# A change to a kernel

A Trainium2 kernel in raw Bass for eight cores. Each change is traced through the code before it is run; then its result is given, and at the end why.

## The inputs

From the reference program:

~~~python
kernel_name = 'mk_audio_tower_d1_tok_audfeat256_r4_fd2af5'
~~~

The reference program's inputs, by name, type and shape, before any split over the cores:

~~~text
x: float32 [32, 750, 64]
L0_tok_w: float32 [5, 1, 64]
L0_tok_b: float32 [64]
L0_tok_gamma: float32 [64]
L0_tok_beta: float32 [64]
L0_tok_alpha: float32 [64]
L0_attn_f_in_w: float32 [256, 64]
L0_attn_f_conv_w: float32 [128, 4]
L0_attn_f_conv_b: float32 [128]
L0_attn_f_xproj_w: float32 [48, 128]
L0_attn_f_dt_w: float32 [128, 16]
L0_attn_f_dt_b: float32 [128]
L0_attn_f_A_log: float32 [128, 16]
L0_attn_f_D: float32 [128]
L0_attn_f_out_w: float32 [64, 128]
L0_attn_b_in_w: float32 [256, 64]
L0_attn_b_conv_w: float32 [128, 4]
L0_attn_b_conv_b: float32 [128]
L0_attn_b_xproj_w: float32 [48, 128]
L0_attn_b_dt_w: float32 [128, 16]
L0_attn_b_dt_b: float32 [128]
L0_attn_b_A_log: float32 [128, 16]
L0_attn_b_D: float32 [128]
L0_attn_b_out_w: float32 [64, 128]
L0_ffn_gate_w: float32 [64, 8]
L0_ffn_gate_b: float32 [8]
L0_ffn_W1: float32 [8, 64, 128]
L0_ffn_b1: float32 [8, 128]
L0_ffn_W2: float32 [8, 128, 64]
L0_ffn_b2: float32 [8, 64]
~~~

## The kernel

This version passes the check below. Parts that the changes do not touch are left out, as marked.

~~~python
from contextlib import ExitStack
import concourse.bass as bass
from concourse import mybir
ALU = mybir.AluOpType
ACT = mybir.ActivationFunctionType
AX = mybir.AxisListType
F32 = mybir.dt.float32
P = 128
CORES = 8
ALL_CLIPS, TOKENS, CH = 32, 375, 64
CLIPS = ALL_CLIPS // CORES
PAIRS = CLIPS // 2
T = TOKENS
TAPS = 5
DIN, NSTATE, RANK, CTAPS = 128, 16, 16, 4
PAD = CTAPS - 1
SHIFT = CTAPS // 2
TP = T + SHIFT
ND, NN = 32, 4
DG, NG = DIN // ND, NSTATE // NN
UNITS = 2 * CLIPS
RING = 4
STEPS = UNITS * DG
EXPERTS, HID = 8, 128
CHUNKS, CT = 3, 125
ST_SLOTS = 6
PAIR, EPAIRS = 2, EXPERTS // 2
AHEAD, DEC_SLOTS = 4, 5
FIRST_TAP, LATER_TAPS = (1, 0, 1), ((0, 1, 0), (2, 1, 1), (3, 0, 2), (4, 1, 2))
LOG_MARGIN = 2.0 ** -23
HALF_ROOT = 0.5 ** 0.5
NATURAL, SILU, GELU = "natural_log_exp_and_others", "silu_and_others", "gelu_and_others"
COLS = {}
for _name, _n in (("tok_w", TAPS), ("tok_b", 1), ("gamma", 1), ("beta", 1), ("alpha", 1), ("conv_b", 2), ("dt_b", 2),
                  ("D", 2), ("a_log", 2 * DG * NG), ("b1", EXPERTS), ("eps_clip", 1), ("eps_ln", 1), ("one", 1), ("minus_margin", 1)):
    COLS[_name] = (sum(n for _, n in COLS.values()), _n)
NCOLS = sum(n for _, n in COLS.values())
SHAPES = {
# ... lines 39 to 44 left out
GROUPS = ((0, 1), (1, 1), (2, 2), (4, 2), (6, 2))
AWAITED = 2
GROUP_OF = {first + i: m for m, (first, count) in enumerate(GROUPS) for i in range(count)}
def hid(c, first, last):
    return [("hid", c, e) for e in range(first, last)]
def warm(first, last):
    return [("warm", i) for i in range(first, last)]
BEFORE = {
    'pe': [('warm', 0), ('warm', 1), ('warm', 2), ('wdt',), ('warm', 3), ('warm', 4), ('warm', 5), ('warm', 6), ('warm', 7),
        ('warm', 8), ('mean', 0), ('warm', 9), ('gvar', 0), ('warm', 10), ('warm', 11), ('warm', 12), ('warm', 13),
        ('warm', 14), ('cen', 0), ('cen', 1), ('warm', 15), ('warm', 16), ('var', 0), ('var', 1), ('x', 0), ('x', 1),
        ('x', 2), ('x', 3), ('dt', 0), ('bc', 0), ('dt', 1), ('bc', 1), ('du', 0), ('du', 1), ('mean', 1), ('gvar', 1),
        ('spread', 0), ('warm', 17), ('spread', 1), ('warm', 18), ('spread', 2), ('dt', 2), ('warm', 19), ('warm', 20),
        ('warm', 21), ('spread', 3), ('dt', 3), ('warm', 22)],
    'act': [('conv', 0), ('wdt',), ('conv', 1), ('gvar', 0), ('cen', 0), ('cen', 1), ('var', 0), ('var', 1), ('x', 0),
        ('x', 1), ('x', 2), ('x', 3), ('dt', 0), ('softplus', 0), ('dt', 1), ('softplus', 1), ('gvar', 1), ('half wo',),
        ('spread', 0), ('spread', 1), ('spread', 2), ('dt', 2), ('spread', 3), ('dt', 3), ('cen', 2), ('cen', 3),
        ('softplus', 2), ('bc', 2)],
    'pool': [('series', 2), ('excess', 2)],
    'dve': [('conv', 0), ('mean', 0), ('prelu', 0), ('un', 0), ('un', 1), ('conv', 1), ('bc', 0), ('delta', 0), ('du', 0),
        ('delta', 1), ('bc', 1), ('mean', 1)],
}
BESIDE = {
    'pe': {
        1: [('cen', 2), ('bc', 2), ('cen', 3), ('warm', 24), ('var', 2), ('warm', 25), ('bc', 3)],
        3: [('warm', 23), ('var', 3)],
        5: [('z', 0), ('z', 1), ('z', 2)],
        6: [('sum', 0), ('z', 3), ('x', 4), ('x', 5), ('z', 4)],
        7: [('x', 6), ('x', 7), ('z', 5), ('z', 6), ('z', 7)],
        9: [('sum', 1)],
        10: [('dt', 4), ('dt', 5), ('bc', 4), ('bc', 5), ('out', 0)],
        12: [('ecen', 0), ('dt', 6), ('evar', 0)],
        13: [('dt', 7), ('sum', 2), ('bc', 6)],
        15: [('logit', 0)],
        17: [('bc', 7), ('hid', 0, 0), ('sum', 3)],
# ... lines 80 to 85 left out
        24: [('cwt', 0), ('hid', 1, 1), ('sum', 5), ('base', 0), ('hid', 1, 2)],
        26: [('hid', 1, 3), ('hid', 1, 4), ('hid', 1, 5), ('hid', 1, 6), ('out', 2)],
        27: [('hid', 1, 7), ('ecen', 2), ('exp', 1, 0)],
        29: [('sum', 6), ('cwt', 1), ('evar', 2), ('exp', 1, 1), ('exp', 1, 2), ('exp', 1, 3), ('logit', 2)],
        31: [('hid', 2, 0), ('hid', 2, 1), ('base', 1), ('hid', 2, 2), ('hid', 2, 3), ('hid', 2, 4), ('hid', 2, 5),
            ('hid', 2, 6), ('exp', 2, 0), ('exp', 2, 1), ('late warm', 0), ('hid', 2, 7), ('late warm', 1), ('sum', 7),
            ('cwt', 2), ('out', 3), ('late warm', 2), ('ecen', 3), ('exp', 2, 2), ('evar', 3), ('late warm', 3),
            ('exp', 2, 3), ('late base', 2), ('logit', 3), ('hid', 3, 0), ('hid', 3, 1), ('hid', 3, 2), ('hid', 3, 3),
            ('last exp', 0), ('late warm', 4), ('hid', 3, 4), ('hid', 3, 5), ('last exp', 1), ('hid', 3, 6), ('hid', 3, 7),
            ('last exp', 2), ('cwt', 3), ('last exp', 3), ('late base', 3), ('late warm', 5)],
    },
    'act': {
        0: [('relu', 2)],
        1: [('var', 2), ('bc', 3)],
        3: [('var', 3), ('z', 0), ('z', 1), ('z', 2)],
        4: [('z', 3), ('x', 4), ('x', 5), ('z', 4), ('x', 6), ('x', 7), ('z', 5), ('z', 6), ('z', 7)],
        6: [('dt', 4), ('dt', 5), ('bc', 4), ('softplus', 3), ('bc', 5)],
        7: [('add', 0)],
        10: [('ecen', 0), ('relu', 3), ('dt', 6), ('dt', 7), ('evar', 0)],
# ... lines 105 to 116 left out
    'dve': {
# ... lines 118 to 126 left out
        (22, 1): [('prod', 0, 0)],
        (22, 2): [('eun', 1)],
        (22, 3): [('prod', 0, 1), ('gate', 4)],
        (23, 1): [('prod', 0, 2)],
        (24, 0): [('prod', 0, 3)],
        (25, 3): [('result', 0)],
        (26, 0): [('gate', 5)],
        (29, 0): [('prod', 1, 0)],
        (29, 2): [('eun', 2)],
        (30, 0): [('prod', 1, 1), ('prod', 1, 2)],
        (30, 1): [('gate', 6), ('prod', 1, 3)],
        (31, 0): [('result', 1)],
        (31, 2): [('gating', 2)],
    },
    'pool': {
        0: [('total', 2)],
        3: [('du', 2)],
        10: [('series', 3), ('excess', 3), ('total', 3)],
        13: [('du', 3), ('series', 4), ('excess', 4)],
        15: [('total', 4)],
# ... lines 147 to 152 left out
AFTER = {
    'dve': [('prod', 2, 0), ('prod', 2, 1), ('gate', 7), ('prod', 2, 2), ('eun', 3), ('prod', 2, 3), ('gating', 3),
        ('result', 2), ('prod', 3, 0), ('prod', 3, 1), ('last sum', 0), ('prod', 3, 2), ('last sum', 1), ('last sum', 2),
        ('prod', 3, 3), ('last sum', 3), ('last sum', 4), ('last sum', 5)],
}
GATING_AT = {0: (68, 85), 1: (93, 111), 2: (121, 150)}
LAST_SUMS = 6
GATING_OPS = 16
GATING_EARLY = 13
BELOW_ALL = 3e38
JOB_KINDS = {"mean", "gvar", "cen", "var", "wdt", "x", "z", "dt", "bc", "spread", "out", "ecen", "evar", "logit", "cwt", "hid",
             "exp", "base"}
ORDER = BEFORE["pe"] + [e for s in range(STEPS) for e in BESIDE["pe"].get(s, [])] + AFTER.get("pe", [])
NUMBER = {job: i for i, job in enumerate(e for e in ORDER if e[0] in JOB_KINDS)}
def clip_and_direction(n):
    return divmod(n, 2)
def layouts(np, i):
    f = np.float32
    both = lambda a: np.concatenate([a, a], axis=0)
    arrays = {"x": i["x"].reshape(PAIRS, 2, TOKENS, 2, CH).transpose(0, 1, 4, 3, 2).reshape(PAIRS, P, 2, TOKENS)}
    cols = np.zeros((P, NCOLS), f)
    def put(name, value, k=0):
        value = np.asarray(value).reshape(P, -1)
        at = COLS[name][0] + k
        cols[:, at:at + value.shape[1]] = value
# ... lines 178 to 222 left out
    sum_n = np.zeros((P, ND), f)
    sum_n[row, d_of] = 1
# ... lines 225 to 231 left out
def build(nc, d, out, bc_dram, dl_dram):
    with ExitStack() as ctx:
        def sb(name, shape):
            return ctx.enter_context(nc.sbuf_tensor(name, shape, F32))
        def ps(name, shape):
            return ctx.enter_context(nc.psum_tensor(name, shape, F32))
        def sem(name):
            return ctx.enter_context(nc.semaphore(name))
# ... lines 240 to 248 left out
        skip = sb("skip", [P, 2, P])
        wdt = sb("wdt", [P, 2, DIN])
        decay = sb("decay", [P, 2, 2 * DG * NG])
        cen, sq, rstd = (sb(n, [P, 2, TP]) for n in ("cen", "sq", "rstd"))
        un = sb("un", [P, CLIPS, T + 2 * PAD])
        xs, sz = (sb(n, [P, UNITS, T]) for n in ("xs", "sz"))
        delta = sb("delta", [P, 2, T])
        du = sb("du", [P, RING, T])
        bc = sb("bc", [2 * NSTATE, 2, T])
# ... lines 258 to 261 left out
        states = sb("states", [P, ST_SLOTS, NG, T])
        yz = sb("yz", [P, 2, T])
        eun = sb("eun", [P, T])
        hidden = sb("hidden", [P, EXPERTS, T])
        logits, probs, candidate, second_choice = (
            sb(n, [CT, CHUNKS, EXPERTS]) for n in ("logits", "probs", "candidate", "second_choice"))
        weight = sb("weight", [CT, CLIPS, CHUNKS, EXPERTS])
        weight_t = sb("weight_t", [CHUNKS * EXPERTS, CT])
        prod = x_or_prod[0:CT].rearrange("p (e c n) -> p e c n", e=EXPERTS, c=CHUNKS)
        result = sb("result", [CT, 2, CHUNKS, CH])
        negative = eun
        ps_du = ps("ps_du", [P, 2, 512])
        ps_y = ps("ps_y", [P, 512])
        ps_b = ps("ps_b", [P, 3 * 512])
        ps_job = ps("ps_job", [P, 2, 512])
        spare = ps_b[0:CT, NG * T:NG * T + CHUNKS + EXPERTS + CHUNKS * EXPERTS]
        of_token = spare[:, 0:CHUNKS]
        rank = spare[:, CHUNKS:CHUNKS + EXPERTS].unsqueeze(1).to_broadcast([CT, CHUNKS, EXPERTS])
        first_choice = spare[:, CHUNKS + EXPERTS:].rearrange("p (c e) -> p c e", c=CHUNKS)
        loaded = {n: sem("in_" + n) for n in SHAPES}
        x_in = [sem(f"x_in{q}") for q in range(PAIRS)]
        x_zeroed = sem("x_zeroed")
        pads_zeroed = sem("pads_zeroed")
        weighted_last = sem("weighted_last")
        tap_added = [sem(f"tap_added{q}") for q in range(PAIRS)]
        stat_step = sem("stat_step")
        deviation_step = sem("deviation_step")
        clip_std_ready = sem("clip_std_ready")
        prelu_step = sem("prelu_step")
        prelu_done = sem("prelu_done")
        pool_weights = sem("pool_weights")
        act_decay = sem("act_decay")
        job_ready = sem("job_ready")
        job_taken = [sem("job_taken0"), sem("job_taken1")]
        sq_ready = sem("sq_ready")
        log_var_made = sem("log_var_made")
        rstd_ready = sem("rstd_ready")
        abs_ready = sem("abs_ready")
        exp_ready = sem("exp_ready")
        hsq_ready = sem("hsq_ready")
        log_made = sem("log_made")
        half_ready = sem("half_ready")
        series_ready = sem("series_ready")
# ... lines 305 to 310 left out
        du_ready = sem("du_ready")
        d_in = [sem("d_in0"), sem("d_in1")]
        b_in0 = sem("b_in0")
        bc_in = [sem("bc_in0"), sem("bc_in1")]
        du_rep = sem("du_rep")
        decay_ready = sem("decay_ready")
        drive_ready = sem("drive_ready")
        state_ready = sem("state_ready")
        weighted = sem("weighted")
        summed = sem("summed")
        gated = sem("gated")
        wo_halved = sem("wo_halved")
        esq_ready = sem("esq_ready")
        elog_var_made = sem("elog_var_made")
        erstd_ready = sem("erstd_ready")
        last_exp = sem("last_exp")
        last_weighed = sem("last_weighed")
        late_base = sem("late_base")
        late_result = sem("late_result")
        last_summed = sem("last_summed")
        gathered = sem("gathered")
        gating = sem("gating")
        exps_ready = sem("exps_ready")
        rank_placed = sem("rank_placed")
        stored = [sem("stored0"), sem("stored1")]
        def col(name, k=0):
            at = COLS[name][0] + k
            return w["cols"][:, at:at + 1]
        def bank(job):
            return ps_job[:, NUMBER[job] % 2]
        def late_bank(n):
            return ps_du[:, 0] if n == CLIPS - 2 else ps_y
        def wait_base(eng, n):
            if n < CLIPS - 2:
                wait_job(eng, ("base", n))
            else:
                eng.wait_ge(late_base, n - (CLIPS - 3))
        def wait_result(eng, n):
            if n < CLIPS - 2:
                wait_taken(eng, ("base", n))
            else:
                eng.wait_ge(late_result, 1)
        def wait_job(eng, job):
            eng.wait_ge(job_ready, NUMBER[job] + 1)
        def taken(job):
            return job_taken[NUMBER[job] % 2]
        def wait_taken(eng, job):
            eng.wait_ge(taken(job), NUMBER[job] // 2 + 1)
        def wait(eng, semaphore, count):
            if count > 0:
                eng.wait_ge(semaphore, count)
        def wait_loaded(eng, *names):
            for name in names:
                eng.wait_ge(loaded[name], 16)
        def wait_xs(eng, n):
            wait_taken(eng, ("x", n))
        def ring(m):
            first, count = GROUPS[m]
            return slice(first % RING, first % RING + count)
        def pieces(m):
            first, count = GROUPS[m]
            return slice(first % 2, first % 2 + count)
        def seg(r):
            return slice(1, T) if r == 0 else slice(0, T - 1)
        block = ctx.enter_context(nc.Block())
        @block.sync
        def _(sp):
            def load(name):
                sp.dma_start(w[name][:], d[name]).then_inc(loaded[name], 16)
            def write_bc(m):
                first, count = GROUPS[m]
                for n in range(first, first + count):
                    wait_taken(sp, ("bc", n))
                sp.dma_start(bc_dram[:, first:first + count], bc[:, pieces(m)]).then_inc(bc_out, 16)
            def write_delta(m):
                first, count = GROUPS[m]
                sp.wait_ge(dl_ready, m + 1)
                sp.dma_start(dl_dram[:, first:first + count], delta[:, pieces(m)]).then_inc(dl_out, 16)
            def read_delta(n):
                sp.wait_ge(dl_out, 16 * (GROUP_OF[n] + 1))
                wait(sp, decay_ready, DG * (n - 2))
                for k in range(NN):
                    sp.dma_start(drep[ND * k:ND * k + ND, n % 2], dl_dram[:, n].rearrange("(g d) t -> d g t", g=DG))\
                      .then_inc(d_in[n % 2], 16)
            def read_bc(n):
                sp.wait_ge(bc_out, 16 * (GROUP_OF[n] + 1))
                wait(sp, drive_ready, 2 * DG * (n - 1))
                wait(sp, weighted, DG * (n - 1))
                for parts, done in ((slice(0, 1), b_in0), (slice(1, 2), bc_in[0])) if n == 0 else ((slice(0, 2), bc_in[n % 2]),):
                    for k in range(NN):
                        src = bc_dram[NSTATE * parts.start + k:NSTATE * parts.stop:NN, n].unsqueeze(0)
                        sp.dma_start(bcrep[ND * k:ND * k + ND, n % 2, parts].rearrange("p a b t -> p (a b) t"),
                                     src.to_broadcast([ND, src.shape[1], T])).then_inc(done, 16)
            sp.dma_start(x[:, 0, :, 1:T + 1], d["x"][0]).then_inc(x_in[0], 16)
            for name in ("average", "wx", "conv_rep", "xdt", "dtw", "wbc", "ident"):
# ... lines 406 to 428 left out
            for at in range(2):
                sp.wait_ge(stored[at], 16 * (CLIPS // 2))
        @block.tensor
        def _(pe):
            def mm(*args, **kw):
                return pe.matmul(*args, skip_group_check=True, **kw)
            def run(products, ready):
                for i, (o, weight, moving) in enumerate(products):
                    m = mm(o, weight, moving, start=(i == 0), stop=(i == len(products) - 1))
                m.then_inc(ready, 1)
            def job(entry):
                kind = entry[0]
                n = entry[1] if len(entry) > 1 else 0
                if kind == "du":
                    replicate_du(n)
                    return
                if kind == "sum":
                    sum_states(n)
                    return
                if kind == "late warm":
                    pe.wait_ge(drive_ready, 2 * STEPS)
                    mm(ps_du[:, 1, 0:P], w["average"][:], w["average"][:], start=True, stop=True)
                    return
                if kind == "warm":
                    wait_loaded(pe, "average")
                    mm(ps_y[:, T:T + P], w["average"][:], w["average"][:], start=True, stop=True)
                    return
                if kind in ("late base", "last exp"):
                    last_clip(entry)
                    return
                to = bank(entry)
                if kind == "mean":
                    pe.wait_ge(stat_step, 2 * n + 2)
                    wait_loaded(pe, "average")
                    products = [(to[:, 0:1], w["average"][:], mean_var[:, n, 0:1])]
                elif kind == "gvar":
# ... lines 465 to 477 left out
                elif kind == "x":
                    c, r = clip_and_direction(n)
                    wait_taken(pe, ("var", c))
                    pe.wait_ge(pads_zeroed, 1)
                    pe.wait_ge(pool_weights, 2)
# ... lines 483 to 515 left out
                                 w["ident"][0:CT, 0:CT])]
                elif kind == "hid":
                    e = entry[2]
                    wait_taken(pe, ("evar", n))
                    wait_loaded(pe, "w1")
                    products = [(to[:, 0:T], w["w1"][:, e], eun[:])]
                elif kind == "exp":
                    wait_pair(n, entry[2])
                    products = None
                else:
                    wait_loaded(pe, "b2")
                    wait_taken(pe, ("cwt", n))
                    products = None
                wait(pe, taken(entry), NUMBER[entry] // 2)
                if products is not None:
                    run(products, job_ready)
                elif kind == "out":
                    rows = slice(CH * (n % 2), CH * (n % 2) + CH)
                    mm(to[rows, 0:T], w["ident"][rows, rows], h[rows, n // 2], start=True, stop=False)
                    pe.wait_ge(wo_halved, 1)
                    for r in range(2):
                        pe.wait_ge(gated, 2 * n + r + 1)
                        m = mm(to[rows, 0:T], w["wo"][:, r], yz[:, r], start=False, stop=(r == 1))
                    m.then_inc(job_ready, 1)
                elif kind == "cen":
                    for copy in range(2):
                        rows = slice(CH * copy, CH * copy + CH)
                        m = mm(to[rows, 0:TP], w["twin"][:, n % 2, rows], h_padded[:, n // 2, SHIFT * copy:SHIFT * copy + TP],
                               start=True, stop=True)
                    m.then_inc(job_ready, 1)
                elif kind == "wdt":
                    for r in range(2):
                        m = mm(to[:, DIN * r:DIN * r + DIN], w["xdt"][:, r], w["dtw"][:, r], start=True, stop=True)
                    m.then_inc(job_ready, 1)
                elif kind == "logit":
                    for ch in range(CHUNKS):
                        m = mm(to[0:CT, EXPERTS * ch:EXPERTS * ch + EXPERTS], eun[:, ch:T:CHUNKS], w["gate_w"][:],
                               start=True, stop=True)
                    m.then_inc(job_ready, 1)
                elif kind == "exp":
                    pair_outputs(to, entry[2]).then_inc(job_ready, 1)
                else:
                    start_base(to, n).then_inc(job_ready, 1)
            def wait_pair(n, pair):
                for e in range(PAIR * pair, PAIR * pair + PAIR):
                    wait_taken(pe, ("hid", n, e))
                wait_loaded(pe, "w2")
            def pair_outputs(to, pair):
                for i in range(PAIR):
                    for ch in range(CHUNKS):
                        at = (i * CHUNKS + ch) * CH
                        m = mm(to[0:CT, at:at + CH], hidden[:, PAIR * pair + i, ch:T:CHUNKS], w["w2"][:, PAIR * pair + i],
                               start=True, stop=True)
                return m
            def start_base(to, n):
                rows = slice(CH * (n % 2), CH * (n % 2) + CH)
                mm(to[0:CT, 0:CHUNKS * CH], weight_t[:], w["b2"][:], start=True, stop=False)
                for ch in range(CHUNKS):
                    m = mm(to[0:CT, CH * ch:CH * ch + CH], h[rows, n // 2, ch:T:CHUNKS], w["ident"][rows, rows],
                           start=False, stop=(ch == CHUNKS - 1))
                return m
            def last_clip(entry):
                n = CLIPS - 1
                if entry[0] == "last exp":
                    pair = entry[1]
                    wait_pair(n, pair)
                    if pair == 2:
                        pe.wait_ge(gating, GATING_OPS * (n + 1))
                    if pair >= 3:
                        pe.wait_ge(last_weighed, pair - 2)
                    pair_outputs(ps_b[:, 512 * (pair % 3):512 * (pair % 3) + 512], pair).then_inc(last_exp, 1)
                else:
                    n = entry[1]
                    wait_loaded(pe, "b2")
                    wait_taken(pe, ("cwt", n))
                    pe.wait_ge(drive_ready, 2 * STEPS)
                    start_base(late_bank(n), n).then_inc(late_base, 1)
            def replicate_du(step):
                n, g = divmod(step, DG)
                if step == 0:
                    wait_loaded(pe, "sel_d")
                pe.wait_ge(du_ready, GROUP_OF[n] + 1)
                wait(pe, drive_ready, 2 * (step - 1))
                mm(ps_du[:, step % 2, 0:T], w["sel_d"][:, g], du[:, n % RING], start=True, stop=True).then_inc(du_rep, 1)
            def sum_states(n):
                wait(pe, gated, n)
                mm(ps_y[:, 0:T], skip[:, n % 2], xs[:, n], start=True, stop=False)
                if n == UNITS - 1:
                    pe.wait_ge(weighted_last, 1)
                pe.wait_ge(weighted, DG * n + DG)
                for k in range(NG):
                    for g in range(DG):
                        m = mm(ps_y[ND * g:ND * g + ND, 0:T], w["sum_n"][:], states[:, (DG * n + g) % ST_SLOTS, k],
                               start=False, stop=(k == NG - 1))
                m.then_inc(summed, DG)
            for entry in BEFORE["pe"]:
                job(entry)
            wait_loaded(pe, "sum_n")
            pe.wait_ge(pool_weights, 4)
            for step in range(STEPS):
                if 0 < step < STEPS - 1:
                    replicate_du(step + 1)
                for entry in BESIDE["pe"].get(step, []):
                    job(entry)
# ... lines 620 to 622 left out
        def _(act):
            loaded_table = [None]
            def table(name):
                if loaded_table[0] != name:
                    act.preload_act_table_set(name)
                    loaded_table[0] = name
            def take(job, to, func=ACT.Copy, **kw):
                wait_job(act, job)
                rows, columns = to.shape
                act.activation(to, bank(job)[0:rows, 0:columns], func, **kw).then_inc(taken(job), 1)
            def beside(entry):
                kind = entry[0]
# ... lines 635 to 647 left out
                elif kind == "gvar":
                    table(NATURAL)
                    wait_job(act, entry)
                    act.activation(log_var[:, n:n + 1], bank(entry)[:, 0:1], ACT.Ln, bias=col("eps_clip")).then_inc(taken(entry), 1)
                    wait_taken(act, entry)
                    act.activation(scale[:, n:n + 1], log_var[:, n:n + 1], ACT.Exp, scale=-0.5).then_inc(clip_std_ready, 1)
                elif kind == "wdt":
                    wait_job(act, entry)
                    act.activation(wdt[:].rearrange("p a b -> p (a b)"), bank(entry)[:, 0:2 * DIN], ACT.Copy)\
                       .then_inc(taken(entry), 1)
                elif kind == "cen":
                    wait_job(act, entry)
                    if n > 1:
                        wait_taken(act, ("var", n - 2))
                    act.activation(sq[:, n % 2], bank(entry)[:, 0:TP], ACT.Square).then_inc(sq_ready, 1)
                    take(entry, cen[:, n % 2])
                elif kind == "var":
# ... lines 665 to 670 left out
                elif kind == "dt":
                    wait_job(act, entry)
                    wait(act, dl_ready, GROUP_OF[n] if GROUP_OF[n] >= AWAITED else 0)
                    act.activation(exp_part[:, n % 2], bank(entry)[:, 0:T], ACT.Abs, bias=col("dt_b", n % 2)).then_inc(abs_ready, 1)
                    if GROUP_OF[n] >= AWAITED:
                        take(entry, positive_part[:, n % 2], ACT.Relu, bias=col("dt_b", n % 2))
# ... lines 677 to 744 left out
            def decays(step):
                n, g = divmod(step, DG)
                r = n % 2
                act.wait_ge(d_in[n % 2], 16 * NN * (n // 2 + n % 2))
                wait(act, state_ready, 2 * (step - DEC_SLOTS + 1))
                table(NATURAL)
                for k in range(NG):
                    at = (r * DG + g) * NG + k
                    ins = act.activation(dec[:, step % DEC_SLOTS, k * T + 1:k * T + T], drep[:, n % 2, g, seg(r)], ACT.Exp,
                                         scale=decay[:, 1, at:at + 1])
                ins.then_inc(decay_ready, 1)
# ... lines 756 to 771 left out
        def _(v):
            def beside(entry):
# ... lines 774 to 794 left out
                elif kind == "prelu":
                    one = slice(n, n + 1)
                    v.wait_ge(clip_std_ready, n + 1)
                    wait_taken(v, ("mean", n))
                    v.tensor_scalar(scale[:, one], scale[:, one], col("gamma"), None, ALU.mult).then_inc(prelu_step, 1)
                    v.wait_ge(prelu_step, 4 * n + 1)
                    v.scalar_tensor_tensor(shift[:, one], clip_mean[:, one], scale[:, one], col("beta"), ALU.mult, ALU.subtract)\
# ... lines 802 to 805 left out
                    v.wait_ge(prelu_step, 4 * n + 3)
                    v.tensor_scalar(negative[:], h[:, n], 0.0, col("alpha"), ALU.min, ALU.mult).then_inc(prelu_step, 1)
                    v.wait_ge(prelu_step, 4 * n + 4)
                    v.scalar_tensor_tensor(h[:, n], h[:, n], 0.0, negative[:], ALU.max, ALU.add).then_inc(prelu_done, 1)
                elif kind == "un":
                    v.wait_ge(rstd_ready, n + 1)
                    v.tensor_tensor(un[:, n, PAD - SHIFT:PAD + T], cen[:, n % 2], bank(("var", n))[:, 0:TP], ALU.mult)\
                     .then_inc(taken(("var", n)), 1)
                elif kind == "delta":
                    at = pieces(n)
                    v.wait_ge(abs_ready, n + 1)
                    v.tensor_scalar(positive_part[:, at], bank(("dt", n))[:, 0:T].unsqueeze(1), col("dt_b", n), 0.0, ALU.add, ALU.max)\
                     .then_inc(taken(("dt", n)), 1)
                    v.wait_ge(exp_ready, n + 1)
                    v.tensor_scalar(series[:, at], exp_part[:, at], -0.5, 1.0, ALU.mult, ALU.add).then_inc(half_ready, 1)
                    v.wait_ge(half_ready, n + 1)
                    v.tensor_tensor(series[:, at], exp_part[:, at], series[:, at], ALU.mult).then_inc(series_ready, 1)
                    v.wait_ge(log_made, n + 1)
                    v.wait_ge(series_ready, n + 1)
# ... lines 825 to 828 left out
                elif kind == "du":
                    wait_xs(v, n)
                    v.wait_ge(dl_ready, n + 1)
                    v.tensor_tensor(du[:, ring(n)], delta[:, pieces(n)], xs[:, n:n + 1], ALU.mult).then_inc(du_ready, 1)
                elif kind == "bc":
                    wait_job(v, entry)
                    v.tensor_copy(bc[:, n % 2], bank(entry)[0:2 * NSTATE, 0:T]).then_inc(taken(entry), 1)
                elif kind == "eun":
                    v.wait_ge(erstd_ready, n + 1)
                    if n:
                        wait_job(v, ("hid", n - 1, EXPERTS - 1))
                    v.tensor_tensor(eun[:], cen[:, 0, 0:T], bank(("evar", n))[:, 0:T], ALU.mult).then_inc(taken(("evar", n)), 1)
                elif kind == "prod":
                    pair = entry[2]
                    if n < CLIPS - 1:
                        job = ("exp", n, pair)
                        wait_job(v, job)
                        outputs = bank(job)
                    else:
# ... lines 848 to 853 left out
                    ins = v.tensor_tensor(prod[:, experts],
                                          outputs[0:CT, 0:PAIR * CHUNKS * CH].rearrange("p (e c n) -> p e c n", e=PAIR, c=CHUNKS),
                                          weight[:, n, :, experts].rearrange("p c e -> p e c").unsqueeze(3)
                                          .to_broadcast([CT, PAIR, CHUNKS, CH]), ALU.mult)
                    ins.then_inc(taken(job) if n < CLIPS - 1 else last_weighed, 1)
                elif kind == "result":
                    wait_base(v, n)
                    v.wait_ge(gathered, 3 * n + 3)
                    wait(v, stored[n % 2], 16 * (n // 2))
                    early = n < CLIPS - 2
                    v.tensor_tensor(result[:, n % 2], token_rows(bank(("base", n)) if early else late_bank(n)), prod[:, 0], ALU.add)\
                     .then_inc(taken(("base", n)) if early else late_result, 1)
                elif kind == "last sum":
                    to = result[:, (CLIPS - 1) % 2]
                    if n == 3:
                        wait_base(v, CLIPS - 1)
                        wait(v, stored[(CLIPS - 1) % 2], 16 * ((CLIPS - 1) // 2))
                    v.wait_ge(last_weighed, min(n + 2, EPAIRS) if n < 2 else EPAIRS - 1 if n < 4 else EPAIRS)
                    wait(v, last_summed, n)
                    o, a, b = ((prod[:, 0:2], prod[:, 0:2], prod[:, 2:4]), (prod[:, 0:2], prod[:, 0:2], prod[:, 4:6]),
                               (prod[:, 0], prod[:, 0], prod[:, 1]), (to, token_rows(ps_y), prod[:, 0]),
                               (to, to, prod[:, 6]), (to, to, prod[:, 7]))[n]
                    v.tensor_tensor(o, a, b, ALU.add).then_inc(last_summed, 1)
                elif kind == "gate":
                    gate(n)
                elif kind == "gating":
                    for i in range(next_op[n], GATING_OPS + 1):
                        gating_op(n, i)
            def token_rows(tile):
                return tile[0:CT, 0:CHUNKS * CH].rearrange("p (c n) -> p c n", c=CHUNKS)
            next_op = [0] * CLIPS
            def gating_op(c, i):
# ... lines 886 to 891 left out
                if i == 0:
# ... lines 893 to 895 left out
                    v.tensor_tensor(logits[:], bank(("logit", c))[0:CT, 0:CHUNKS * EXPERTS].rearrange("p (a b) -> p a b", a=CHUNKS),
                                    w["gate_b"][:], ALU.add).then_inc(taken(("logit", c)), 1)
                    return
                if i == GATING_EARLY:
# ... lines 900 to 925 left out
            def between(step, point):
                for entry in BESIDE["dve"].get((step, point), []):
                    beside(entry)
                place = 4 * step + point
                for c, (first, then) in GATING_AT.items():
                    for i in range(next_op[c], GATING_OPS + 1):
                        if place == (first + i if i < GATING_EARLY else then + i - GATING_EARLY):
                            gating_op(c, i)
            def scan(step):
# ... lines 935 to 944 left out
                for i in range(2):
                    wait(v, state_ready, 2 * step - 1 + i)
                    part = slice(i * half, i * half + half)
                    v.tensor_tensor(ps_b[:, part].rearrange("p (a b) -> p a b", b=T),
                                    ps_du[:, step % 2, 0:T].unsqueeze(1).to_broadcast([P, NG // 2, T]),
                                    bcrep[:, n % 2, 0, NG // 2 * i:NG // 2 * i + NG // 2], ALU.mult).then_inc(drive_ready, 1)
                    between(step, i)
                if n == 0:
                    wait_taken(v, ("spread", g))
                else:
                    v.wait_ge(decay_ready, step - DG + 1)
                wait(v, summed, step - ST_SLOTS + 1)
                for i in range(2):
                    v.wait_ge(drive_ready, 2 * step + 1 + i)
                    part = slice(i * half, i * half + half)
                    order = slice(None) if r == 0 else slice(None, None, -1)
                    v.tensor_tensor_scan(states[:, step % ST_SLOTS].rearrange(flat)[:, part][:, order],
                                         dec[:, step % DEC_SLOTS, r + i * half:r + i * half + half][:, order],
                                         ps_b[:, part][:, order], 0.0, ALU.mult, ALU.add).then_inc(state_ready, 1)
                    between(step, 2 + i)
            def gate(n):
                c, r = clip_and_direction(n)
                v.wait_ge(summed, DG * n + DG)
                wait_taken(v, ("z", n))
                if c:
                    wait_job(v, ("out", c - 1))
                v.tensor_tensor(yz[:, r], ps_y[:, 0:T], sz[:, n], ALU.mult).then_inc(gated, 1)
            v.memset(dec[:, :, 0:NG * T + 1:T], 0.0)
            v.memset(un[:, :, 0:PAD - SHIFT], 0.0)
            v.memset(un[:, :, PAD + T:], 0.0)
            v.memset(h_padded[:, :, 0:SHIFT], 0.0)
            v.memset(h_padded[:, :, SHIFT + T:], 0.0).then_inc(pads_zeroed, 1)
            wait_loaded(v, "cols")
            for entry in BEFORE["dve"][:3]:
                beside(entry)
            wait_loaded(v, "rank")
# ... lines 981 to 993 left out
        def _(g):
            def beside(entry):
                kind = entry[0]
                n = entry[1] if len(entry) > 1 else 0
                if kind == "gather":
                    _, c, i = entry
                    if i == 0:
                        for pair in range(EPAIRS):
                            wait_taken(g, ("exp", c, pair))
                    wait(g, gathered, 3 * c + i)
                    half = EXPERTS >> (i + 1)
                    g.tensor_tensor(prod[:, 0:half], prod[:, 0:half], prod[:, half:2 * half], ALU.add).then_inc(gathered, 1)
                    return
                at = pieces(n)
# ... lines 1008 to 1020 left out
                else:
# ... lines 1022 to 1025 left out
                    if first >= RING:
                        g.wait_ge(du_rep, DG * (first + count - RING))
                    g.tensor_tensor(du[:, ring(n)], delta[:, at], xs[:, first:first + count], ALU.mult).then_inc(du_ready, 1)
            def weight_states(step):
                n = step // DG
                part = slice(0, NG if step < STEPS - 1 else NG // 2)
                g.wait_ge(bc_in[n % 2], 16 * NN * (n // 2 + 1))
                g.wait_ge(state_ready, 2 * step + (2 if step < STEPS - 1 else 1))
                g.tensor_tensor(states[:, step % ST_SLOTS, part], states[:, step % ST_SLOTS, part], bcrep[:, n % 2, 1, part], ALU.mult)\
                 .then_inc(weighted, 1)
# ... lines 1036 to 1041 left out
            for r in range(2):
                g.tensor_scalar(skip[:, r], w["ident"][:], col("D", r), None, ALU.mult).then_inc(pool_weights, 1)
            g.wait_ge(act_decay, 1)
            g.tensor_scalar(decay[:, 1], decay[:, 0], -1.0, None, ALU.mult).then_inc(pool_weights, 1)
            for entry in BEFORE.get("pool", []):
                beside(entry)
# ... lines 1048 to 1051 left out
def kernel(**inputs):
# ... lines 1053 to 1058 left out
    d = {n: nc.dram_tensor("in_" + n, a.shape, F32, kind="ExternalInput").ap() for n, a in per_core[0].items()}
    out = nc.dram_tensor("out", (CLIPS, TOKENS, CH), F32, kind="ExternalOutput").ap()
    bc_dram = nc.dram_tensor("bc_scratch", (2 * NSTATE, UNITS, TOKENS), F32, kind="Internal").ap()
    dl_dram = nc.dram_tensor("delta_scratch", (DIN, UNITS, TOKENS), F32, kind="Internal").ap()
# ... lines 1063 to 1067 left out
~~~

## The check

Each version is built for the chip and then run in the instruction-level simulator with its race detector on. The run must end, and the outputs must be finite and agree with the reference within bounds. A version can fail by a data race, a semaphore race, a deadlock, NaN or inf, wrong values, a read of memory that it has not written, or a refusal by the build. The simulator fills memory that was never written with NaN and refuses most reads of bytes that still belong to an earlier tile. The race detector takes semaphore waits and drains, with what follows from them, as order. Queue order serves between TensorE's matmuls and transposes, except in the row-tile case below; on another engine it does not order a compute instruction's write after an earlier compute instruction's read, whatever the distance. It also counts as data races, when nothing orders them, two engines on one PSUM bank and 32-partition quadrant, reads included; two matmuls from different row tiles of one tiling mode into one bank and quadrant; and two Pool instructions in which different Q7 cores both read or both write the same 16 partitions, the cores being counted from each operand's start partition. A wait on an engine's compute instruction covers its earlier compute instructions. Most reads of SBUF or PSUM bytes last written under another tensor's name are refused, padding included.

## Change 1, to the kernel above

~~~diff
--- before.py
+++ after.py
@@ -26,6 +26,7 @@
 ST_SLOTS = 6
 PAIR, EPAIRS = 2, EXPERTS // 2
 AHEAD, DEC_SLOTS = 4, 5
+BANKS = 3
 FIRST_TAP, LATER_TAPS = (1, 0, 1), ((0, 1, 0), (2, 1, 1), (3, 0, 2), (4, 1, 2))
 LOG_MARGIN = 2.0 ** -23
 HALF_ROOT = 0.5 ** 0.5
@@ -54,8 +55,8 @@
         ('warm', 8), ('mean', 0), ('warm', 9), ('gvar', 0), ('warm', 10), ('warm', 11), ('warm', 12), ('warm', 13),
         ('warm', 14), ('cen', 0), ('cen', 1), ('warm', 15), ('warm', 16), ('var', 0), ('var', 1), ('x', 0), ('x', 1),
         ('x', 2), ('x', 3), ('dt', 0), ('bc', 0), ('dt', 1), ('bc', 1), ('du', 0), ('du', 1), ('mean', 1), ('gvar', 1),
-        ('spread', 0), ('warm', 17), ('spread', 1), ('warm', 18), ('spread', 2), ('dt', 2), ('warm', 19), ('warm', 20),
-        ('warm', 21), ('spread', 3), ('dt', 3), ('warm', 22)],
+        ('spread', 0), ('spread', 1), ('spread', 2), ('dt', 2),
+        ('spread', 3), ('dt', 3), ],
     'act': [('conv', 0), ('wdt',), ('conv', 1), ('gvar', 0), ('cen', 0), ('cen', 1), ('var', 0), ('var', 1), ('x', 0),
         ('x', 1), ('x', 2), ('x', 3), ('dt', 0), ('softplus', 0), ('dt', 1), ('softplus', 1), ('gvar', 1), ('half wo',),
         ('spread', 0), ('spread', 1), ('spread', 2), ('dt', 2), ('spread', 3), ('dt', 3), ('cen', 2), ('cen', 3),
@@ -66,8 +67,8 @@
 }
 BESIDE = {
     'pe': {
-        1: [('cen', 2), ('bc', 2), ('cen', 3), ('warm', 24), ('var', 2), ('warm', 25), ('bc', 3)],
-        3: [('warm', 23), ('var', 3)],
+        1: [('cen', 2), ('bc', 2), ('cen', 3), ('var', 2), ('bc', 3)],
+        3: [('var', 3)],
         5: [('z', 0), ('z', 1), ('z', 2)],
         6: [('sum', 0), ('z', 3), ('x', 4), ('x', 5), ('z', 4)],
         7: [('x', 6), ('x', 7), ('z', 5), ('z', 6), ('z', 7)],
@@ -92,7 +93,7 @@
             ('cwt', 2), ('out', 3), ('late warm', 2), ('ecen', 3), ('exp', 2, 2), ('evar', 3), ('late warm', 3),
             ('exp', 2, 3), ('late base', 2), ('logit', 3), ('hid', 3, 0), ('hid', 3, 1), ('hid', 3, 2), ('hid', 3, 3),
             ('last exp', 0), ('late warm', 4), ('hid', 3, 4), ('hid', 3, 5), ('last exp', 1), ('hid', 3, 6), ('hid', 3, 7),
-            ('last exp', 2), ('cwt', 3), ('last exp', 3), ('late base', 3), ('late warm', 5)],
+            ('last exp', 2), ('cwt', 3), ('last exp', 3), ('late base', 3), ],
     },
     'act': {
         0: [('relu', 2)],
@@ -161,7 +162,7 @@
 GATING_EARLY = 13
 BELOW_ALL = 3e38
 JOB_KINDS = {"mean", "gvar", "cen", "var", "wdt", "x", "z", "dt", "bc", "spread", "out", "ecen", "evar", "logit", "cwt", "hid",
-             "exp", "base"}
+             "exp", "base", "sum"}
 ORDER = BEFORE["pe"] + [e for s in range(STEPS) for e in BESIDE["pe"].get(s, [])] + AFTER.get("pe", [])
 NUMBER = {job: i for i, job in enumerate(e for e in ORDER if e[0] in JOB_KINDS)}
 def clip_and_direction(n):
@@ -271,9 +272,8 @@
         result = sb("result", [CT, 2, CHUNKS, CH])
         negative = eun
         ps_du = ps("ps_du", [P, 2, 512])
-        ps_y = ps("ps_y", [P, 512])
         ps_b = ps("ps_b", [P, 3 * 512])
-        ps_job = ps("ps_job", [P, 2, 512])
+        ps_job = ps("ps_job", [P, BANKS, 512])
         spare = ps_b[0:CT, NG * T:NG * T + CHUNKS + EXPERTS + CHUNKS * EXPERTS]
         of_token = spare[:, 0:CHUNKS]
         rank = spare[:, CHUNKS:CHUNKS + EXPERTS].unsqueeze(1).to_broadcast([CT, CHUNKS, EXPERTS])
@@ -292,7 +292,7 @@
         pool_weights = sem("pool_weights")
         act_decay = sem("act_decay")
         job_ready = sem("job_ready")
-        job_taken = [sem("job_taken0"), sem("job_taken1")]
+        job_taken = [sem(f"job_taken{b}") for b in range(BANKS)]
         sq_ready = sem("sq_ready")
         log_var_made = sem("log_var_made")
         rstd_ready = sem("rstd_ready")
@@ -317,8 +317,6 @@
         drive_ready = sem("drive_ready")
         state_ready = sem("state_ready")
         weighted = sem("weighted")
-        summed = sem("summed")
-        gated = sem("gated")
         wo_halved = sem("wo_halved")
         esq_ready = sem("esq_ready")
         elog_var_made = sem("elog_var_made")
@@ -337,9 +335,9 @@
             at = COLS[name][0] + k
             return w["cols"][:, at:at + 1]
         def bank(job):
-            return ps_job[:, NUMBER[job] % 2]
+            return ps_job[:, NUMBER[job] % BANKS]
         def late_bank(n):
-            return ps_du[:, 0] if n == CLIPS - 2 else ps_y
+            return ps_du[:, n - (CLIPS - 2)]
         def wait_base(eng, n):
             if n < CLIPS - 2:
                 wait_job(eng, ("base", n))
@@ -353,9 +351,9 @@
         def wait_job(eng, job):
             eng.wait_ge(job_ready, NUMBER[job] + 1)
         def taken(job):
-            return job_taken[NUMBER[job] % 2]
+            return job_taken[NUMBER[job] % BANKS]
         def wait_taken(eng, job):
-            eng.wait_ge(taken(job), NUMBER[job] // 2 + 1)
+            eng.wait_ge(taken(job), NUMBER[job] // BANKS + 1)
         def wait(eng, semaphore, count):
             if count > 0:
                 eng.wait_ge(semaphore, count)
@@ -442,16 +440,13 @@
                 if kind == "du":
                     replicate_du(n)
                     return
-                if kind == "sum":
-                    sum_states(n)
-                    return
                 if kind == "late warm":
                     pe.wait_ge(drive_ready, 2 * STEPS)
                     mm(ps_du[:, 1, 0:P], w["average"][:], w["average"][:], start=True, stop=True)
                     return
                 if kind == "warm":
                     wait_loaded(pe, "average")
-                    mm(ps_y[:, T:T + P], w["average"][:], w["average"][:], start=True, stop=True)
+                    mm(ps_b[:, 0:P], w["average"][:], w["average"][:], start=True, stop=True)
                     return
                 if kind in ("late base", "last exp"):
                     last_clip(entry)
@@ -522,11 +517,13 @@
                 elif kind == "exp":
                     wait_pair(n, entry[2])
                     products = None
+                elif kind == "sum":
+                    products = None
                 else:
                     wait_loaded(pe, "b2")
                     wait_taken(pe, ("cwt", n))
                     products = None
-                wait(pe, taken(entry), NUMBER[entry] // 2)
+                wait(pe, taken(entry), NUMBER[entry] // BANKS)
                 if products is not None:
                     run(products, job_ready)
                 elif kind == "out":
@@ -534,7 +531,7 @@
                     mm(to[rows, 0:T], w["ident"][rows, rows], h[rows, n // 2], start=True, stop=False)
                     pe.wait_ge(wo_halved, 1)
                     for r in range(2):
-                        pe.wait_ge(gated, 2 * n + r + 1)
+                        wait_taken(pe, ("sum", 2 * n + r))
                         m = mm(to[rows, 0:T], w["wo"][:, r], yz[:, r], start=False, stop=(r == 1))
                     m.then_inc(job_ready, 1)
                 elif kind == "cen":
@@ -554,6 +551,8 @@
                     m.then_inc(job_ready, 1)
                 elif kind == "exp":
                     pair_outputs(to, entry[2]).then_inc(job_ready, 1)
+                elif kind == "sum":
+                    sum_states(to, n)
                 else:
                     start_base(to, n).then_inc(job_ready, 1)
             def wait_pair(n, pair):
@@ -597,17 +596,16 @@
                 pe.wait_ge(du_ready, GROUP_OF[n] + 1)
                 wait(pe, drive_ready, 2 * (step - 1))
                 mm(ps_du[:, step % 2, 0:T], w["sel_d"][:, g], du[:, n % RING], start=True, stop=True).then_inc(du_rep, 1)
-            def sum_states(n):
-                wait(pe, gated, n)
-                mm(ps_y[:, 0:T], skip[:, n % 2], xs[:, n], start=True, stop=False)
+            def sum_states(to, n):
+                mm(to[:, 0:T], skip[:, n % 2], xs[:, n], start=True, stop=False)
                 if n == UNITS - 1:
                     pe.wait_ge(weighted_last, 1)
                 pe.wait_ge(weighted, DG * n + DG)
                 for k in range(NG):
                     for g in range(DG):
-                        m = mm(ps_y[ND * g:ND * g + ND, 0:T], w["sum_n"][:], states[:, (DG * n + g) % ST_SLOTS, k],
+                        m = mm(to[ND * g:ND * g + ND, 0:T], w["sum_n"][:], states[:, (DG * n + g) % ST_SLOTS, k],
                                start=False, stop=(k == NG - 1))
-                m.then_inc(summed, DG)
+                m.then_inc(job_ready, 1)
             for entry in BEFORE["pe"]:
                 job(entry)
             wait_loaded(pe, "sum_n")
@@ -871,7 +869,7 @@
                     v.wait_ge(last_weighed, min(n + 2, EPAIRS) if n < 2 else EPAIRS - 1 if n < 4 else EPAIRS)
                     wait(v, last_summed, n)
                     o, a, b = ((prod[:, 0:2], prod[:, 0:2], prod[:, 2:4]), (prod[:, 0:2], prod[:, 0:2], prod[:, 4:6]),
-                               (prod[:, 0], prod[:, 0], prod[:, 1]), (to, token_rows(ps_y), prod[:, 0]),
+                               (prod[:, 0], prod[:, 0], prod[:, 1]), (to, token_rows(late_bank(CLIPS - 1)), prod[:, 0]),
                                (to, to, prod[:, 6]), (to, to, prod[:, 7]))[n]
                     v.tensor_tensor(o, a, b, ALU.add).then_inc(last_summed, 1)
                 elif kind == "gate":
@@ -953,7 +951,8 @@
                     wait_taken(v, ("spread", g))
                 else:
                     v.wait_ge(decay_ready, step - DG + 1)
-                wait(v, summed, step - ST_SLOTS + 1)
+                if step >= ST_SLOTS:
+                    wait_job(v, ("sum", (step - ST_SLOTS) // DG))
                 for i in range(2):
                     v.wait_ge(drive_ready, 2 * step + 1 + i)
                     part = slice(i * half, i * half + half)
@@ -964,11 +963,11 @@
                     between(step, 2 + i)
             def gate(n):
                 c, r = clip_and_direction(n)
-                v.wait_ge(summed, DG * n + DG)
+                wait_job(v, ("sum", n))
                 wait_taken(v, ("z", n))
                 if c:
                     wait_job(v, ("out", c - 1))
-                v.tensor_tensor(yz[:, r], ps_y[:, 0:T], sz[:, n], ALU.mult).then_inc(gated, 1)
+                v.tensor_tensor(yz[:, r], bank(("sum", n))[:, 0:T], sz[:, n], ALU.mult).then_inc(taken(("sum", n)), 1)
             v.memset(dec[:, :, 0:NG * T + 1:T], 0.0)
             v.memset(un[:, :, 0:PAD - SHIFT], 0.0)
             v.memset(un[:, :, PAD + T:], 0.0)
~~~

### Trace

1. The hunks, in order.
 - `BANKS = 3` is added.
 - 'pe' BEFORE and BESIDE lose warms 17 to 25 and late warm 5.
 - "sum" joins `JOB_KINDS`, so `NUMBER` is renumbered.
 - `ps_y` goes, and `ps_job` becomes [P, 3, 512].
 - `job_taken` becomes three semaphores; `summed` and `gated` vanish.
 - `bank`, `taken`, `wait_taken` and the PE wait now divide by BANKS.
 - `late_bank(n)` becomes `ps_du[:, n - 2]`.
 - Warm matmuls now write `ps_b[:, 0:P]`.
 - 'out' waits `wait_taken(pe, ("sum", 2 * n + r))`.
 - `sum_states` writes its job bank and increments `job_ready` by 1.
 - The fourth last sum reads `late_bank(CLIPS - 1)`.
 - The scan waits on the sum job, and `gate` reads the sum's bank and increments its taken.

2. PSUM space. Before: ps_du 2 + ps_y 1 + ps_b 3 + ps_job 2 = 8 banks. After: 2 + 3 + 3 = 8. Each `[.., 512]` fp32 slice is one 2 KiB bank, so the sum still fits the eight banks.

3. Warm target. Do warms collide with DVE on ps_b bank 0? The remaining warms, 0 to 16, all stand before `('du', 0)` in the PE list. DVE's first printed write of that bank is the drive of step 0, which reads ps_du from `du` 0. The Trainium skill's page on TensorE says matmuls start and complete in program order, so a du_rep wait would cover the warms. That wait lies in the left-out lines of scan. The rank words lie at column 1500 and on, which is bank 2, while the warms touch columns 0 to 127 of bank 0. Nothing printed shows a conflict.

4. late_bank. Clip 2 uses ps_du bank 0 and clip 3 uses bank 1. Late warms 0 to 4 write bank 1 and all precede `('late base', 3)` in the list. Late warm and late base both wait `drive_ready` 2 * 32 = 64, so every DVE read of ps_du by the drives is over. The removed late warm 5 would have followed late base 3 into the same bank; its removal is what keeps that bank's sum intact. The reader, last sum 3, goes through last sum 2's chain, and last sum 3 itself runs `wait_base(v, CLIPS - 1)`, so the data are there.

5. The scan's wait. Old: `summed >= step - 5`, with 4 added per sum. At step 6 that was 1, hence sum 0; at step 10 it was 5, hence sum 1; at step 31 it was 26, hence sum 6. New: (6-6)//4 = 0, (10-6)//4 = 1, (31-6)//4 = 6. The two agree at each.

6. The counts. Each job makes one `job_ready` increment on PE, in order, and `m.then_inc(job_ready, 1)` for sum keeps `NUMBER + 1` right. Each bank's taken receives one increment per job from that job's reader, and the bank's next job waits for `NUMBER // 3` of them, so different takers on one semaphore stay in order. The 'out' waits match the old `gated` counts: sum 2n + r taken means gate 2n + r ran.

7. The new dependency. A sum now holds a job bank until its gate, so the third job after a sum waits for that gate. Can the gate sit behind that same job on DVE? The printed sums are tested.
 - Sum 5, PE step 24: `('sum', 5), ('base', 0), ('hid', 1, 2)`, then step 26 `('hid', 1, 3)`. hid(1,3) waits for gate 5 at DVE (26, 0). Before it DVE has `(25, 3): [('result', 0)]`, which needs base 0, already issued. PE's `replicate_du(26)` came at step 25, so DVE reaches (26, 0). This one closes as far as printed.
 - Sum 7, PE step 31: sum 7, cwt 2, out 3, ecen 3. DVE's AFTER has prod(2,0), prod(2,1), then gate 7; exp(2,0) and exp(2,1) precede sum 7 in PE's list. It closes.
 - Sums 0 to 4 have gates or neighbours in left-out lines and are not decided here.

8. Sum 6, PE step 29: `[('sum', 6), ('cwt', 1), ('evar', 2), ('exp', 1, 1), ('exp', 1, 2), ...]`. All four kinds are in `JOB_KINDS`. With NUMBER[sum 6] = m, cwt 1 is m+1, evar 2 is m+2 and exp(1,1) is m+3. Since (m+3) % 3 = m % 3, exp(1,1) uses sum 6's bank. Its line `wait(pe, taken(entry), NUMBER[entry] // BANKS)` needs m//3 + 1 increments, which is the number of jobs in that bank up to and including sum 6. That last increment comes only from `gate(6)`, by `.then_inc(taken(("sum", n)), 1)`.

9. Where does gate 6 run? The DVE table is not altered by the diff: `(30, 0): [('prod', 1, 1), ('prod', 1, 2)]` and `(30, 1): [('gate', 6), ('prod', 1, 3)]`. In scan, `between(step, i)` runs point 0 after the first drive and point 1 after the second. So prod(1,1) is issued before gate 6 on the same queue. prod(1,1) does `job = ("exp", n, pair)` and `wait_job(v, job)`, which needs job_ready m+4, made only by exp(1,1) on PE.

10. Is there a way out? PE stands at exp(1,1) waiting for gate 6, and DVE stands at prod(1,1) waiting for exp(1,1). VectorE's queue is strict FIFO and its wait blocks what follows. On PE, later jobs stand behind the wait, so no later job adds to either semaphore. Could the taken count be filled by another job of that bank? Every earlier job there gives exactly one increment, and the next one after sum 6 is exp(1,1) itself. Before the change sum was no job: exp(1,1)'s bank wait was for an earlier two-bank job, and gate 6 added to `gated`, so no cycle existed.

11. Does DVE get that far? `replicate_du(30)` is issued at the start of PE step 29, ahead of sum 6, and step 29's scan needs only sum (29-6)//4 = 5. If some earlier left-out place blocks instead, the result is a stop as well. Sum 6 waits for `weighted` 28, covering steps 0 to 27, which does not depend on step 30.

12. Weighing. The accumulator counts, the late banks and the scan waits close on printed lines. The cycle between exp(1,1) on PE and prod(1,1) ahead of gate 6 on DVE is certain on every schedule, since both queues are in order and the banks follow from NUMBER alone. The warm writes into ps_b are at most a question of an unseen line. The forecast is that the run stops with PE and DVE waiting for each other near step 30.

Verdict before the run: it deadlocks (chance of passing: 4 in 100).

### Result

The version deadlocked.

~~~text
DeadlockException: Deadlock detected!
simulate(): machine quiescent with 30 timeline(s) still parked — deadlock:
  Core 0: PE waits for ACT, ACT waits for PE.
  Core 0: PE is stuck at I-849 (Matmult, kernel.py:432): job_taken1 (Sem135) is 29 and must be >= 30. ACT I-1592 (Activation, kernel.py:630) would add 1, but comes 11 instructions after I-1576, where ACT is stuck; 11 more instructions would add to it.
  Core 0: ACT is stuck at I-1576 (Activation, kernel.py:630): job_ready (Sem133) is 91 and must be >= 96. PE I-854 (Matmult, kernel.py:432) would add 1, but comes 5 instructions after I-849, where PE is stuck; 31 more instructions would add to it.
  Core 0: SP is stuck at I-193 (DMACopy, kernel.py:426): job_taken1 (Sem135) is
~~~

## Trying a fix

Steps 8 to 10 found it: job_ready 91 leaves PE at exp(1,1), number 91, whose job_taken1 >= 30 needs sum 6, number 88, taken. ACT's 96 is hid(2,0), downstream. Gate 6 must precede prod(1,1) on DVE; its inputs are ready there.

~~~diff
--- before.py
+++ after.py
@@ -135,6 +135,6 @@
         (29, 0): [('prod', 1, 0)],
         (29, 2): [('eun', 2)],
-        (30, 0): [('prod', 1, 1), ('prod', 1, 2)],
-        (30, 1): [('gate', 6), ('prod', 1, 3)],
+        (30, 0): [('gate', 6), ('prod', 1, 1), ('prod', 1, 2)],
+        (30, 1): [('prod', 1, 3)],
         (31, 0): [('result', 1)],
         (31, 2): [('gating', 2)],
~~~

Gate 6 needs sum 6, z 6 and out 2, all ahead of exp(1,1) on PE, so it frees the bank before DVE waits for that job. Counts and space stay as they were. Sum 7 waits for prod(2,0), and ecen 3 for gate 7; both close on printed order. A left-out line about the late banks or about ps_b could still hide a race, which is the remaining risk. Chance of passing: 88 in 100.

The patched version passed the check.

The pass confirms that gate 6 ahead of `('prod', 1, 1)` frees the bank, and that no second deadlock or race shows; the patched version was not run on a chip. It cures the fault and gives up no part of the change: `prod(1,1)` and `prod(1,2)` now follow gate 6, whose sum stands ahead of exp(1,1) on PE anyway. Sum 7's place needs no mending.

## Why change 1 failed

A job in a rotating bank may start only when the reader of the job `BANKS` numbers before it has run, and that reader must not stand behind the new job's own reader on one in-order queue. This comes from the code's waits and the Trainium skill's strict FIFO for VectorE. Before the change the same DVE order was safe: sums had `ps_y` and `gated`, so exp(1,1) did not wait for gate 6. A chip would hang too (not run).

The trace in hindsight. The forecast was right, and by the real cause; steps 8 to 10 decided it and hold. Step 12's pair, "PE and DVE waiting for each other", differs from the printed PE and ACT pair. The printed part of the message names no DVE instruction, so DVE's place is inferred: the recount supports it, and so does the pass after a swap in DVE's order alone. Step 3 rested on left-out scan lines, and step 7 left sums 0 to 4 undecided. The failing run got past those sums' bank reuse, and the pass of the patched version settles the warm writes for the simulator's check.

To carry over. When a result with its own PSUM bank is moved into a rotating pool, find the job that reuses its bank, and check that on the consumer's in-order queue nothing ahead of the releasing instruction waits for that job, or for anything that can only come after it.
